# A change to a kernel

A Trainium2 kernel in raw Bass. Each change is traced through the code before it is run; then its result is given, and at the end why.

## The inputs

From the reference program:

~~~python
kernel_name = 'mk_cond_resid_d4_seqx_r8_8c8696'
~~~

The reference program's inputs, by name, type and shape:

~~~text
x: float32 [8, 256, 128]
cond_8: float32 [8, 8]
L0_cond_weight: float32 [8, 128, 128]
L0_cond_mask: float32 [128, 128]
L0_cond_bias: float32 [128]
L1_cond_W_base: float32 [128, 128]
L1_cond_b_base: float32 [128]
L1_cond_As: float32 [8, 16, 128]
L1_cond_Bs: float32 [8, 128, 16]
L2_cond_skill_gate: float32 [8, 128, 512]
L2_cond_skill_up: float32 [8, 128, 512]
L2_cond_skill_down: float32 [8, 512, 128]
L2_cond_shared_gate: float32 [128, 512]
L2_cond_shared_up: float32 [128, 512]
L2_cond_shared_down: float32 [512, 128]
L3_cond_W_up: float32 [8, 256, 128]
L3_cond_b_up: float32 [8, 256]
L3_cond_W_gate: float32 [8, 256, 128]
L3_cond_b_gate: float32 [8, 256]
L3_cond_W_down: float32 [8, 128, 256]
L3_cond_b_down: float32 [8, 128]
~~~

## The kernel

This version passes the check below. Parts that the changes do not touch are left out, as marked.

~~~python
from contextlib import ExitStack
import numpy as np
import concourse.bass as bass
from concourse import mybir
F32 = mybir.dt.float32
F32R = mybir.dt.float32r
I32 = mybir.dt.int32
ALU = mybir.AluOpType
ACT = mybir.ActivationFunctionType
AX_X = mybir.AxisListType.X
P = 128
B, S, D = 8, 256, 128
E = 8
RANK = 16
LORA_SCALE = 32.0 / RANK
I_MOE = 512
H_L3 = 256
TOKENS = B * S
PAIR = 2 * S
PAIRS = B // 2
SLAB = 3 * 256
SLAB_GU = 512
HALVES = I_MOE // 256
SLABS_EXPERTS = E * HALVES
SLABS_L3 = E
SHARED_AT = (SLABS_EXPERTS + SLABS_L3) * SLAB
SLABS = SLABS_EXPERTS + SLABS_L3 + HALVES
MOE_LAYER_SCALE = 1.0 / 12
TBLK = D // RANK
UNITS_SHARED = PAIRS * 4
UNITS_ROUTED = B * 4
PREPS = UNITS_ROUTED + B
R0 = UNITS_SHARED
T0 = UNITS_SHARED + UNITS_ROUTED
W_SLOTS = 4
H_SLOTS = 4
DOWN_LAG = 3
ACC_AT = 2
ACC_BIAS = 2
WARM_UP = 4
GU_DVE = 256
GU_DVE_L3 = 128
DVE_ROUNDS = 2
POOL_SUMS = range(2, 4)
OUT_GROUPS = ((0, 1), (1, 2), (2, 3), (4, 5), (3, 4), (5, 6), (6, 7), (7, 8))
DMA = 16
C_BLOCK = 0
C_DELTA = C_BLOCK + E
C_RANK = C_DELTA + RANK
C_IDENT = C_RANK + E
C_COLS = C_IDENT + P
def build(nc, xT, cond, consts, w_l0, lin, vecs, l0_bias, slabs, outT):
    with ExitStack() as ctx:
        def sb(name, shape, dt=F32):
            return ctx.enter_context(nc.sbuf_tensor(name, shape, dt))
        def bank(name):
            return ctx.enter_context(nc.psum_tensor(name, [P, 512], F32))
        def sem(name):
            return ctx.enter_context(nc.semaphore(name))
        w_all = sb("w_all", [P, SLABS * SLAB])
        x_in = sb("x_in", [P, TOKENS])
        cond_sb = sb("cond_sb", [P, B, E])
        const_sb = sb("const_sb", [P, C_COLS])
        w_l0_sb = sb("w_l0_sb", [P, TBLK, P])
        lin_sb = sb("lin_sb", [P, 4, P])
        bias_row = sb("bias_row", [P, P])
        vec_sb = sb("vec_sb", [P, 2 + 5 * E])
        block_of = const_sb[:, C_BLOCK:C_BLOCK + E]
        delta = const_sb[:, C_DELTA:C_DELTA + RANK]
        rank_e = const_sb[:, C_RANK:C_RANK + E]
        ident = const_sb[:, C_IDENT:C_IDENT + P]
        mask, lora_a, lora_bT, w_baseT = (lin_sb[:, k, :] for k in range(4))
        bias_l0, bias_l1 = vec_sb[:, 0:1], vec_sb[:, 1:2]
        bias_l3 = vec_sb[:, 2:].rearrange("p (k e) -> p k e", e=E)
        cond_blk = sb("cond_blk", [P, B, E])
        cond_row = sb("cond_row", [P, B])
        cond_scaled = sb("cond_scaled", [P, B])
        y_diag = sb("y_diag", [P, B, RANK])
        lora_bw = sb("lora_bw", [P, B, P])
        base_i = sb("base_i", [P, P])
        a_bias_prod = sb("a_bias_prod", [P, P])
        a_bias = sb("a_bias", [P, 1])
        a_bias_y = sb("a_bias_y", [P, B])
# ... lines 84 to 86 left out
        c_b = sb("c_b", [P, B])
        x_res = sb("x_res", [P, TOKENS])
        x_hi = sb("x_hi", [P, TOKENS], F32R)
        x_lo = sb("x_lo", [P, TOKENS], F32R)
        top1 = sb("top1", [P, B])
        shifted = sb("shifted", [P, B, E])
# ... lines 93 to 95 left out
        hit = sb("hit", [P, 2, B, E])
        key = sb("key", [P, B, E])
        first = sb("first", [P, 2, B])
        one_hot = sb("one_hot", [P, 2, B, E])
        rest = sb("rest", [P, B, E])
# ... lines 101 to 110 left out
        sh_hi = sb("sh_hi", [P, HALVES * SLAB], F32R)
        sh_lo = sb("sh_lo", [P, HALVES * SLAB], F32R)
# ... lines 113 to 122 left out
        acc_ps = ctx.enter_context(nc.psum_tensor("acc", [P, 2 * 512], F32))
        spare = [bank("spare0"), bank("spare1")]
        last_gate = [gate_ps[1][:, 0:S], gate_ps[0][:, 0:S]]
        last_up = [up_ps[1][:, 0:S], spare[1][:, 0:S]]
        m_banks = [gate_ps[0], up_ps[0], gate_ps[1], up_ps[1]]
        d_small, d_vecs, d_bias_row, d_lin, d_w_l0, d_w_l0b, d_x, d_experts, d_l3 = (
            sem(n) for n in ("d_small", "d_vecs", "d_bias_row", "d_lin", "d_w_l0", "d_w_l0b", "d_x", "d_experts", "d_l3"))
        d_shared = [sem("d_shared0"), sem("d_shared1")]
        d_out = sem("d_out")
        dve_step, zeros_ready = sem("dve_step"), sem("zeros_ready")
        scaled_ready, bias_prod_ready = sem("scaled_ready"), sem("bias_prod_ready")
        y_ready, bw_ready, bw_ready2 = sem("y_ready"), sem("bw_ready"), sem("bw_ready2")
        w0_sum, lora_sum = sem("w0_sum"), sem("lora_sum")
        w0_ready, r1_ready = sem("w0_ready"), sem("r1_ready")
        m_sum, m_ready = sem("m_sum"), sem("m_ready")
        a_bias_ready, c_sum = sem("a_bias_ready"), sem("c_sum")
        x2_sum, x2_ready, x2_second_ready, x2_hi, x2_lo_first, x2_lo = (
            sem(n) for n in ("x2_sum", "x2_ready", "x2_second_ready", "x2_hi", "x2_lo_first", "x2_lo"))
        shift_ready, exp_ready, table_ready = sem("shift_ready"), sem("exp_ready"), sem("table_ready")
        sh_hi_ready, sh_lo_ready = sem("sh_hi_ready"), sem("sh_lo_ready")
        gate_ready, up_ready = sem("gate_ready"), sem("up_ready")
# ... lines 144 to 146 left out
        acc_read = sem("acc_read")
# ... lines 148 to 152 left out
        def acc(group, n):
            return acc_ps[:, bass.ds((group % 2) * 512, n)]
        def l3_acc(t):
            return (acc(0, S), acc(1, S), spare[0][:, 0:S])[t % 3]
        def slab_of(engine, q):
            return engine.value_load(slab_at[0:1, bass.ds(q, 1)], min_val=0, max_val=SHARED_AT - SLAB)
        def x2_ps(b):
            if b < 2:
                return spare[b][:, 0:S]
            return (acc_ps[:, 512:1024], spare[0], spare[1])[b // 2 - 1][:, (b % 2) * S:(b % 2 + 1) * S]
        def rows(ap, b):
            return ap.unsqueeze(1).to_broadcast([P, b, ap.shape[-1]])
        @block.sync
        def _(sp):
            sp.dma_start(cond_sb[:, :, :], cond.unsqueeze(0).to_broadcast([P, B, E])).then_inc(d_small, DMA)
            sp.dma_start(const_sb[:, :], consts).then_inc(d_small, DMA)
            sp.dma_start(w_l0_sb[:, 0:4, :], w_l0[:, 0:4, :]).then_inc(d_w_l0, DMA)
            sp.dma_start(lin_sb[:, :, :], lin).then_inc(d_lin, DMA)
            sp.dma_start(w_l0_sb[:, 4:8, :], w_l0[:, 4:8, :]).then_inc(d_w_l0b, DMA)
            sp.dma_start(bias_row[:, :], l0_bias.unsqueeze(0).to_broadcast([P, P])).then_inc(d_bias_row, DMA)
            sp.dma_start(vec_sb[:, :], vecs).then_inc(d_vecs, DMA)
            sp.dma_start(x_in[:, :], xT).then_inc(d_x, DMA)
            for k, arrived in enumerate(d_shared):
                at = slice(SHARED_AT + k * SLAB, SHARED_AT + (k + 1) * SLAB)
                sp.dma_start(w_all[:, at], slabs[:, at]).then_inc(arrived, DMA)
            for e in range(E):
                at = slice(e * HALVES * SLAB, (e + 1) * HALVES * SLAB)
                sp.dma_start(w_all[:, at], slabs[:, at]).then_inc(d_experts, DMA)
            for e in range(0, E, 2):
                at = slice((SLABS_EXPERTS + e) * SLAB, (SLABS_EXPERTS + e + 2) * SLAB)
                sp.dma_start(w_all[:, at], slabs[:, at]).then_inc(d_l3, DMA)
            for first_b, after_b in OUT_GROUPS:
                last_b = after_b - 1
                if last_b in POOL_SUMS:
                    sp.wait_ge(summed, last_b - POOL_SUMS[0] + 1)
                else:
                    sp.wait_ge(acc_read, ACC_BIAS + PAIRS + B + last_b + 1)
                at = slice(first_b * S, after_b * S)
                sp.dma_start(outT[:, at], x_in[:, at]).then_inc(d_out, DMA)
            sp.wait_ge(d_out, len(OUT_GROUPS) * DMA)
        @block.tensor
        def _(pe):
            def mm(out, lhsT, rhs, start, stop):
                return nc.tensor.matmul(out, lhsT, rhs, start=start, stop=stop)
            def split_product(out, a_hi, a_lo, b_hi, b_lo, start=True, stop=True):
                mm(out, a_hi, b_hi, start, False)
                mm(out, a_hi, b_lo, False, False)
                return mm(out, a_lo, b_hi, False, stop)
            pe.wait_ge(zeros_ready, 1)
            for _ in range(WARM_UP):
                mm(acc_ps[:, 0:S], zeros[:, 0:P], zeros[:], True, True)
            pe.wait_ge(y_ready, 1)
            for k in range(2):
                pe.wait_ge((d_w_l0, d_w_l0b)[k], DMA)
                for i in range(4):
                    last = mm(spare[k][:, i * P:(i + 1) * P], w_l0_sb[:, 4 * k + i, :],
                              y_diag[:].rearrange("p b t -> p (b t)"), True, True)
                last.then_inc(w0_sum, 1)
                pe.wait_ge((bw_ready, bw_ready2)[k], 1)
                mm(gate_ps[k][:], lora_a, lora_bw[:, 4 * k:4 * k + 4, :].rearrange("p b o -> p (b o)"),
                   True, True).then_inc(lora_sum, 1)
            pe.wait_ge(d_vecs, DMA)
            pe.wait_ge(a_bias_ready, 1)
            mm(acc_ps[:, 0:B], base_i[:], bias_l0.to_broadcast([P, B]), True, False)
            mm(acc_ps[:, 0:B], lora_bT, a_bias_y[:], False, True).then_inc(c_sum, 1)
            def matrix(p):
                pe.wait_ge(r1_ready, p // 2 + 1)
                pe.wait_ge(w0_ready, 2)
                for b in (2 * p, 2 * p + 1):
                    at = (b % 2) * P
                    last = mm(m_banks[p][:, at:at + P], w0_b[:, b, :], r1_b[:, b, :], True, True)
                last.then_inc(m_sum, 1)
            for p in range(3):
                matrix(p)
            pe.wait_ge(d_x, DMA)
            def x2(p):
                pe.wait_ge(m_ready, p + 1)
                if p == 2:
                    pe.wait_ge(x2_ready, 1)
                if p == 3:
                    pe.wait_ge(x2_second_ready, 1)
                for k in range(2):
                    b = 2 * p + k
                    last = mm(x2_ps(b), m_b[:, b, :],
                              x_in[:, b * S:(b + 1) * S], True, True)
                last.then_inc(x2_sum, 1)
            def banks_free(u, first_use):
                if not first_use:
                    pe.wait_ge(act_done, u - 1 if not isinstance(u, int) or u <= T0 + 1 else T0 + 2 * (u - 1 - T0))
                    pe.wait_ge(prod_done, u - 1)
            def shared_up(p, c, first_use=False):
                u = 4 * p + c
                banks_free(u, first_use)
                at = (c // 2) * SLAB + (c % 2) * P
                tok = bass.ds(p * PAIR, PAIR)
                for out, off, done in ((gate_ps[c % 2], 0, gate_ready), (up_ps[c % 2], 256, up_ready)):
                    w = slice(at + off, at + off + P)
                    split_product(out[:], sh_hi[:, w], sh_lo[:, w], x_hi[:, tok], x_lo[:, tok]).then_inc(done, 1)
            def first_shared_up():
                pe.wait_ge(x2_hi, 1)
                parts = ((gate_ps[0], slice(0, P), gate_ready), (up_ps[0], slice(256, 256 + P), up_ready))
                for out, w, _ in parts:
                    mm(out[:], sh_hi[:, w], x_hi[:, 0:PAIR], True, False)
                    mm(out[:], sh_lo[:, w], x_hi[:, 0:PAIR], False, False)
                pe.wait_ge(x2_lo_first, 1)
                for out, w, done in parts:
                    mm(out[:], sh_hi[:, w], x_lo[:, 0:PAIR], False, True).then_inc(done, 1)
            def hidden_split(u):
                pe.wait_ge(h_hi_done, u + 1)
                pe.wait_ge(h_lo_done, u + 1)
            def acc_bank_free(group):
                pe.wait_ge(acc_read, group + 1)
            def shared_down(p, c):
                u = 4 * p + c
# ... lines 267 to 285 left out
            def slab_down(u, q, slot, out, start, stop):
                hidden_split(u)
                pe.wait_ge(wd_hi_done, q + 1)
                pe.wait_ge(wd_lo_done, q + 1)
                for c in range(2):
                    w = slice(SLAB_GU + c * P, SLAB_GU + (c + 1) * P)
                    h = slice(c * S, (c + 1) * S)
                    last = split_product(out, w_hi[:, slot, w], w_lo[:, slot, w],
                                         h_hi[:, slot, h], h_lo[:, slot, h],
                                         start and c == 0, stop and c == 1)
                last.then_inc(down_done, 1)
            def routed_down(b, j):
                if j == 0:
                    acc_bank_free(PAIRS + b)
                slab_down(R0 + 4 * b + j, 4 * b + j, j, acc(b, S), j == 0, j == 3)
            x2(0)
            matrix(3)
            x2(1)
            for c in range(4):
                pe.wait_ge(sh_hi_ready, c // 2 + 1)
                pe.wait_ge(sh_lo_ready, c // 2 + 1)
                if c < 2:
                    pe.wait_ge(m_ready, 2 * (c + 1))
                if c == 0:
# ... lines 310 to 316 left out
            with pe.Fori(1, PAIRS) as p:
                pe.wait_ge(x2_hi, p + 1)
                pe.wait_ge(x2_lo, p)
                for c in range(4):
# ... lines 321 to 353 left out
            def last_down():
                t = B - 1
                pe.wait_ge(acc_read, ACC_BIAS + PAIRS + B + t - 2)
                pe.wait_ge(wd_hi_done, PREPS)
                pe.wait_ge(wd_lo_done, PREPS)
                for c in range(2):
                    pe.wait_ge(h_hi_done, T0 + t + 1 + c)
                    pe.wait_ge(h_lo_done, T0 + t + 1 + c)
                    w = slice(SLAB_GU + c * P, SLAB_GU + (c + 1) * P)
                    h = slice(c * S, (c + 1) * S)
                    last = split_product(l3_acc(t), w_hi[:, t % 4, w], w_lo[:, t % 4, w],
                                         h_hi[:, t % 4, h], h_lo[:, t % 4, h], c == 0, c == 1)
                last.then_inc(down_done, 1)
# ... lines 367 to 379 left out
            last_down()
        @block.scalar
        def _(act):
            act.wait_ge(shift_ready, 1)
            nc.scalar.activation(expd[:], shifted[:], ACT.Exp).then_inc(exp_ready, 1)
            nc.scalar.activation(table_first[:, 0:1], cond_sb[:, 0, 0:1], ACT.Gelu_apprx_tanh)
            def round_shared(k):
                act.wait_ge(d_shared[k], DMA)
                at = slice(k * SLAB, (k + 1) * SLAB)
                nc.scalar.activation(sh_hi[:, at], w_all[:, SHARED_AT + k * SLAB:SHARED_AT + (k + 1) * SLAB],
                                     ACT.Copy).then_inc(sh_hi_ready, 1)
            def x2(p):
                act.wait_ge(x2_sum, p + 1)
                act.wait_ge(acc_read, ACC_BIAS)
                for b in (2 * p, 2 * p + 1) if p else (0,):
                    last = nc.scalar.activation(x_res[:, b * S:(b + 1) * S], x2_ps(b),
                                                ACT.Identity, bias=c_b[:, b:b + 1])
                last.then_inc(x2_ready, 1)
                act.wait_ge(x2_ready, p + 1)
                if p == 0:
                    act.wait_ge(x2_second_ready, 1)
                at = slice(p * PAIR, (p + 1) * PAIR)
                nc.scalar.activation(x_hi[:, at], x_res[:, at], ACT.Copy).then_inc(x2_hi, 1)
            round_shared(0)
            x2(0)
            round_shared(1)
            x2(1)
            def gelu(u, k):
                act.wait_ge(gate_ready, u + 1)
                if not (isinstance(u, int) and u < 2):
                    act.wait_ge(prod_done, u - 1)
                nc.scalar.activation(h_act[:, k, :], gate_ps[k][:], ACT.Gelu_apprx_tanh).then_inc(act_done, 1)
            def round_h(u, slot):
                act.wait_ge(prod_done, u + 1)
                if not (isinstance(u, int) and u < H_SLOTS):
                    act.wait_ge(down_done, u + 1 - H_SLOTS)
                nc.scalar.activation(h_hi[:, slot, :], h_full[:, slot, :], ACT.Copy).then_inc(h_hi_done, 1)
            def round_gate_up(q):
# ... lines 418 to 463 left out
            def add_bias(t):
                act.wait_ge(down_done, T0 + t + 1)
                act.wait_ge(acc_read, ACC_BIAS + PAIRS + B + t)
                nc.scalar.activation(x_in[:, t * S:(t + 1) * S], l3_acc(t), ACT.Identity,
                                     bias=bias_b[:, 4, t:t + 1]).then_inc(acc_read, 1)
# ... lines 469 to 495 left out
            add_bias(3)
            act.wait_ge(down_done, u + 1 - H_SLOTS)
            for c in range(2):
                act.wait_ge(prod_done, u + 1 + c)
                h = slice(c * S, (c + 1) * S)
                nc.scalar.activation(h_hi[:, t % 4, h], h_full[:, t % 4, h], ACT.Copy).then_inc(h_hi_done, 1)
        @block.gpsimd
        def _(pool):
            pool.wait_ge(scaled_ready, 1)
            pool.wait_ge(d_lin, DMA)
            nc.gpsimd.tensor_tensor(lora_bw[:, 4:8], rows(lora_bT, 4),
                                    cond_scaled[:, 4:8].unsqueeze(2).to_broadcast([P, 4, P]),
                                    ALU.mult).then_inc(bw_ready2, 1)
            for k in range(HALVES):
                pool.wait_ge(d_shared[k], DMA)
                at = slice(k * SLAB, (k + 1) * SLAB)
                pool.wait_ge(sh_hi_ready, k + 1)
                nc.gpsimd.tensor_tensor(sh_lo[:, at], w_all[:, SHARED_AT + k * SLAB:SHARED_AT + (k + 1) * SLAB],
                                        sh_hi[:, at].bitcast(F32), ALU.subtract).then_inc(sh_lo_ready, 1)
            for p in range(1, PAIRS):
                pool.wait_ge(x2_hi, p + 1)
                at = slice(p * PAIR, (p + 1) * PAIR)
                nc.gpsimd.tensor_tensor(x_lo[:, at], x_res[:, at], x_hi[:, at].bitcast(F32),
                                        ALU.subtract).then_inc(x2_lo, 1)
            pool.wait_ge(table_ready, 1)
            pool.wait_ge(d_vecs, DMA)
# ... lines 522 to 524 left out
            def lo_down(q, slot):
                at = pool.value_load(slab_at[0:1, bass.ds(q, 1)], min_val=0, max_val=SHARED_AT - SLAB)
                pool.wait_ge(wd_hi_done, q + 1)
                nc.gpsimd.tensor_tensor(w_lo[:, slot, SLAB_GU:], w_all[:, bass.ds(at + SLAB_GU, SLAB - SLAB_GU)],
                                        w_hi[:, slot, SLAB_GU:].bitcast(F32), ALU.subtract).then_inc(wd_lo_done, 1)
# ... lines 530 to 556 left out
            def add_residual(t):
                pool.wait_ge(acc_read, ACC_BIAS + PAIRS + B + t + 1)
                at = slice(t * S, (t + 1) * S)
                nc.gpsimd.tensor_tensor(x_in[:, at], x_in[:, at], x_res[:, at], ALU.add).then_inc(summed, 1)
# ... lines 561 to 570 left out
        def _(dve):
            V = nc.vector
            steps = [0]
            def then(ins):
                steps[0] += 1
                ins.then_inc(dve_step, 1)
                dve.wait_ge(dve_step, steps[0])
            def over_e(ap):
                return ap.unsqueeze(2).to_broadcast([P, B, E])
            def choose():
                then(V.tensor_tensor(hit[:, 0], cond_sb[:], over_e(top1[:]), ALU.is_equal))
                then(V.tensor_tensor(key[:], hit[:, 0], rows(rank_e, B), ALU.mult))
                then(V.tensor_reduce(first[:, 0], key[:], AX_X, ALU.max))
                then(V.tensor_tensor(one_hot[:, 0], rows(rank_e, B), over_e(first[:, 0]), ALU.is_equal))
            def choose_second():
                then(V.scalar_tensor_tensor(rest[:], one_hot[:, 0], -3.0e38, cond_sb[:], ALU.mult, ALU.add))
                then(V.tensor_reduce(top2[:], rest[:], AX_X, ALU.max))
                then(V.tensor_tensor(hit[:, 1], rest[:], over_e(top2[:]), ALU.is_equal))
                then(V.tensor_tensor(key[:], hit[:, 1], rows(rank_e, B), ALU.mult))
                then(V.tensor_reduce(first[:, 1], key[:], AX_X, ALU.max))
                then(V.tensor_tensor(one_hot[:, 1], rows(rank_e, B), over_e(first[:, 1]), ALU.is_equal))
            def weigh():
                dve.wait_ge(exp_ready, 1)
                then(V.tensor_reduce(exp_sum[:], expd[:], AX_X, ALU.add))
                then(V.reciprocal(exp_sum[:], exp_sum[:]))
                then(V.tensor_tensor(probs[:], expd[:], over_e(exp_sum[:]), ALU.mult))
                then(V.tensor_tensor(picked[:].rearrange("p k b e -> p k (b e)"),
                                     one_hot[:].rearrange("p k b e -> p k (b e)"),
                                     rows(probs[:].rearrange("p b e -> p (b e)"), 2), ALU.mult))
                then(V.tensor_reduce(w_pick[:], picked[:], AX_X, ALU.add))
            def normalise():
# ... lines 602 to 605 left out
                then(V.scalar_tensor_tensor(w_route[:].rearrange("p (b k) -> p k b", k=2), w_norm[:],
                                            MOE_LAYER_SCALE, w_part[:], ALU.mult, ALU.add))
            def tabulate():
                table = slab_at[0:1, 0:UNITS_ROUTED].rearrange("p (b k h) -> p k b h", k=2, h=HALVES)
                for k in range(2):
                    for h in range(HALVES):
                        V.tensor_scalar(table[:, k, :, h], first[0:1, k], -float(HALVES * SLAB),
                                        float((E * HALVES + h) * SLAB), ALU.mult, ALU.add)
                V.tensor_scalar(slab_at[0:1, UNITS_ROUTED:], first[0:1, 0], -float(SLAB),
                                float((SLABS_EXPERTS + E) * SLAB), ALU.mult, ALU.add).then_inc(table_ready, 1)
            def choose_biases():
                then(V.tensor_reduce(bias_b[:], bias_prod[:], AX_X, ALU.add))
            V.memset(zeros[:], 0.0).then_inc(zeros_ready, 1)
            dve.wait_ge(d_small, 2 * DMA)
            then(V.tensor_tensor(cond_blk[:], cond_sb[:], rows(block_of, B), ALU.mult))
            then(V.tensor_reduce(cond_row[:], cond_blk[:], AX_X, ALU.add))
            V.tensor_tensor(y_diag[:], cond_row[:].unsqueeze(2).to_broadcast([P, B, RANK]),
                            rows(delta, B), ALU.mult).then_inc(y_ready, 1)
            V.tensor_scalar(cond_scaled[:], cond_row[:], LORA_SCALE, None, ALU.mult).then_inc(scaled_ready, 1)
            then(V.tensor_reduce(top1[:], cond_sb[:], AX_X, ALU.max))
            V.tensor_tensor(shifted[:], cond_sb[:], over_e(top1[:]), ALU.subtract).then_inc(shift_ready, 1)
            choose()
            dve.wait_ge(d_lin, DMA)
            dve.wait_ge(scaled_ready, 1)
            V.tensor_tensor(lora_bw[:, 0:4], rows(lora_bT, 4),
                            cond_scaled[:, 0:4].unsqueeze(2).to_broadcast([P, 4, P]),
                            ALU.mult).then_inc(bw_ready, 1)
            V.tensor_tensor(base_i[:], ident, w_baseT, ALU.add)
            dve.wait_ge(d_bias_row, DMA)
            then(V.tensor_tensor(a_bias_prod[:], lora_a, bias_row[:], ALU.mult))
            then(V.tensor_reduce(a_bias[:], a_bias_prod[:], AX_X, ALU.add))
            V.tensor_scalar(a_bias_y[:], cond_scaled[:], a_bias[:], None, ALU.mult).then_inc(a_bias_ready, 1)
            for k in range(2):
                dve.wait_ge(w0_sum, k + 1)
                kk = slice(4 * k, 4 * k + 4)
                V.tensor_tensor(
                    w0_b[:].rearrange("o b (k t) -> o k b t", t=RANK)[:, kk],
                    spare[k][:].rearrange("o (k b t) -> o k b t", k=4, t=RANK),
                    mask.rearrange("o (k t) -> o k t", t=RANK)[:, kk].unsqueeze(2).to_broadcast([P, 4, B, RANK]),
                    ALU.mult).then_inc(w0_ready, 1)
                dve.wait_ge(lora_sum, k + 1)
                V.tensor_tensor(r1_b[:, 4 * k:4 * k + 4, :], gate_ps[k][:].rearrange("c (b o) -> c b o", b=4),
                                rows(base_i[:], 4), ALU.add).then_inc(r1_ready, 1)
            dve.wait_ge(r1_ready, 2)
            dve.wait_ge(d_vecs, DMA)
            dve.wait_ge(c_sum, 1)
            V.tensor_scalar(c_b[:], acc_ps[:, 0:B], bias_l1, None, ALU.add).then_inc(acc_read, ACC_BIAS)
            for k in range(PAIRS):
                dve.wait_ge(m_sum, k + 1)
                bb = slice(2 * k, 2 * k + 2)
                V.tensor_tensor(m_b[:, bb, :],
                                m_banks[k][:, 0:2 * P].rearrange("c (b o) -> c b o", b=2),
                                r1_b[:, bb, :], ALU.add).then_inc(m_ready, 1)
                if k == 1:
                    dve.wait_ge(x2_sum, 1)
                    V.tensor_scalar(x_res[:, S:2 * S], x2_ps(1), c_b[:, 1:2], None,
                                    ALU.add).then_inc(x2_second_ready, 1)
                if k == 2:
                    dve.wait_ge(x2_hi, 1)
                    V.tensor_tensor(x_lo[:, 0:PAIR], x_res[:, 0:PAIR], x_hi[:, 0:PAIR].bitcast(F32),
                                    ALU.subtract).then_inc(x2_lo_first, 1)
            choose_second()
            tabulate()
            def lo_h(u, slot):
                dve.wait_ge(h_hi_done, u + 1)
                V.tensor_tensor(h_lo[:, slot, :], h_full[:, slot, :], h_hi[:, slot, :].bitcast(F32),
                                ALU.subtract).then_inc(h_lo_done, 1)
            def full_slot_free(u):
                if not (isinstance(u, int) and u < H_SLOTS):
                    dve.wait_ge(h_lo_done, u + 1 - H_SLOTS)
            def product(u, slot, weight=None):
                k = slot % 2
                full_slot_free(u)
                dve.wait_ge(act_done, u + 1)
                dve.wait_ge(up_ready, u + 1)
                if weight is None:
                    ins = V.tensor_tensor(h_full[:, slot, :], h_act[:, k, :], up_ps[k][:], ALU.mult)
                else:
                    ins = V.scalar_tensor_tensor(h_full[:, slot, :], h_act[:, k, :], weight, up_ps[k][:],
                                                 ALU.mult, ALU.mult)
                ins.then_inc(prod_done, 1)
# ... lines 687 to 691 left out
            def round_x3(b):
                dve.wait_ge(acc_read, ACC_BIAS + PAIRS + b + 1)
                at = bass.ds(b * S, S)
                V.tensor_copy(x_hi[:, at], x_res[:, at]).then_inc(x3_hi, 1)
            def lo_gate_up(q, slot, at=None, split=GU_DVE):
                if at is None:
                    at = slab_of(dve, q)
                dve.wait_ge(gu_hi_done, q + 1)
                V.tensor_tensor(w_lo[:, slot, 0:split], w_all[:, bass.ds(at, split)],
                                w_hi[:, slot, 0:split].bitcast(F32), ALU.subtract).then_inc(gu_lo_done, 1)
            product(0, 0)
            weigh()
            for c in range(1, 4):
                product(c, c)
                lo_h(c - 1, c - 1)
            def shared_pair(p, last):
                for c in range(4):
                    u = 4 * p + c
                    product(u, c)
                    lo_h(u - 1, (c - 1) % 4)
                    if last and c == 0:
                        normalise()
                    if last and c == 3:
                        dve.wait_ge(bias_prod_ready, 5)
                        choose_biases()
                    if c == ACC_AT:
                        add_acc(p - 1, PAIR, 4 * p)
                    if last and c >= 1:
                        lo_gate_up(c - 1, c - 1)
# ... lines 721 to 748 left out
            def l3_slab(q):
                if q not in l3_at:
                    l3_at[q] = slab_of(dve, q)
                return l3_at[q]
            def finish(t):
                dve.wait_ge(down_done, T0 + t + 1)
                at = slice(t * S, (t + 1) * S)
                V.scalar_tensor_tensor(x_in[:, at], l3_acc(t), bias_b[:, 4, t:t + 1], x_res[:, at],
                                       ALU.add, ALU.add).then_inc(acc_read, 1)
# ... lines 758 to 787 left out
            for c in range(2):
# ... lines 789 to 793 left out
                if c == 0:
                    lo_h(u - 1, (u - 1) % 4)
            dve.wait_ge(acc_read, ACC_BIAS + PAIRS + B + 4)
            finish(4)
            for c in range(2):
                dve.wait_ge(h_hi_done, u + 1 + c)
                h = slice(c * S, (c + 1) * S)
                V.tensor_tensor(h_lo[:, t % 4, h], h_full[:, t % 4, h], h_hi[:, t % 4, h].bitcast(F32),
                                ALU.subtract).then_inc(h_lo_done, 1)
            for t in range(5, B):
                finish(t)
def constants():
    p = np.arange(P)
    c = np.zeros((P, C_COLS), np.float32)
    c[:, C_BLOCK:C_BLOCK + E] = p[:, None] // RANK == np.arange(E)
    c[:, C_DELTA:C_DELTA + RANK] = p[:, None] % RANK == np.arange(RANK)
    c[:, C_RANK:C_RANK + E] = E - np.arange(E)
    c[:, C_IDENT:] = np.eye(P)
    return c
def kernel(x, cond_8, L0_cond_weight, L0_cond_mask, L0_cond_bias, L1_cond_W_base, L1_cond_b_base,
           L1_cond_As, L1_cond_Bs, L2_cond_skill_gate, L2_cond_skill_up, L2_cond_skill_down,
           L2_cond_shared_gate, L2_cond_shared_up, L2_cond_shared_down, L3_cond_W_up, L3_cond_b_up,
           L3_cond_W_gate, L3_cond_b_gate, L3_cond_W_down, L3_cond_b_down):
    import concourse.bacc as bacc
    from concourse.bass_utils import run_bass_kernel_spmd
    a = np.asarray
    cat = np.concatenate
    def moe_slabs(gate, up, down):
        n = gate.shape[0]
        cols = [w.reshape(n, D, HALVES, 256).transpose(1, 0, 2, 3) for w in (gate, up)]
        rows = down.reshape(n, HALVES, 2, P, D).transpose(3, 0, 1, 2, 4).reshape(P, n, HALVES, 2 * D)
        return cat([*cols, rows], axis=3).reshape(P, n * HALVES * SLAB)
    up3, gate3 = (a(w).transpose(2, 0, 1) for w in (L3_cond_W_up, L3_cond_W_gate))
    down3 = a(L3_cond_W_down).transpose(2, 0, 1).reshape(2, P, E, D).transpose(1, 2, 0, 3).reshape(P, E, 2 * D)
    slabs = cat([
        moe_slabs(a(L2_cond_skill_gate), a(L2_cond_skill_up), a(L2_cond_skill_down)),
        cat([up3, gate3, down3], axis=2).reshape(P, E * SLAB),
        moe_slabs(a(L2_cond_shared_gate)[None], a(L2_cond_shared_up)[None], a(L2_cond_shared_down)[None]),
    ], axis=1)
    w_l0 = a(L0_cond_weight).reshape(E, D, TBLK, RANK).transpose(0, 3, 2, 1).reshape(P, TBLK, D)
    lin = np.stack([a(L0_cond_mask), a(L1_cond_As).reshape(P, D),
                    a(L1_cond_Bs).transpose(0, 2, 1).reshape(P, D), a(L1_cond_W_base).T], axis=1)
    chunks = [a(v).reshape(E, 2, P).transpose(2, 1, 0).reshape(P, 2 * E) for v in (L3_cond_b_up, L3_cond_b_gate)]
    vecs = cat([a(L0_cond_bias)[:, None], a(L1_cond_b_base)[:, None], *chunks, a(L3_cond_b_down).T], axis=1)
    data = {
        "xT": a(x).transpose(2, 0, 1).reshape(P, TOKENS), "cond": a(cond_8), "consts": constants(),
        "w_l0": w_l0, "lin": lin, "vecs": vecs, "l0_bias": a(L0_cond_bias), "slabs": slabs,
    }
    data = {k: np.ascontiguousarray(v) for k, v in data.items()}
    nc = bacc.Bacc("TRN2", target_bir_lowering=False, num_devices=1)
    args = {k: nc.dram_tensor(k, v.shape, F32, kind="ExternalInput").ap() for k, v in data.items()}
    outT = nc.dram_tensor("outT", (P, TOKENS), F32, kind="ExternalOutput").ap()
    build(nc, outT=outT, **args)
    r = run_bass_kernel_spmd(nc, [data], core_ids=[0])
    got = r.results[0]["outT"]
    return np.ascontiguousarray(got.reshape(P, B, S).transpose(1, 2, 0))
~~~

## The check

Each version is built for the chip and then run in the instruction-level simulator with its race detector on. The run must end, and the outputs must be finite and agree with the reference within bounds. A version can fail by a data race, a semaphore race, a deadlock, NaN or inf, wrong values, a read of memory that it has not written, or a refusal by the build. The simulator fills memory that was never written with NaN and refuses most reads of bytes that still belong to an earlier tile.

## Change 1, to the kernel above

~~~diff
--- before.py
+++ after.py
@@ -44,12 +44,12 @@
 POOL_SUMS = range(2, 4)
 OUT_GROUPS = ((0, 1), (1, 2), (2, 3), (4, 5), (3, 4), (5, 6), (6, 7), (7, 8))
 DMA = 16
-C_BLOCK = 0
-C_DELTA = C_BLOCK + E
-C_RANK = C_DELTA + RANK
-C_IDENT = C_RANK + E
-C_COLS = C_IDENT + P
-def build(nc, xT, cond, consts, w_l0, lin, vecs, l0_bias, slabs, outT):
+C_COND = 0
+C_ROW = C_COND + B * E
+C_DIAG = C_ROW + B
+C_RANK = C_DIAG + B * RANK
+C_COLS = C_RANK + E
+def build(nc, xT, cond, w_l0, lin, vecs, l0_bias, slabs, outT):
     with ExitStack() as ctx:
         def sb(name, shape, dt=F32):
             return ctx.enter_context(nc.sbuf_tensor(name, shape, dt))
@@ -59,23 +59,19 @@
             return ctx.enter_context(nc.semaphore(name))
         w_all = sb("w_all", [P, SLABS * SLAB])
         x_in = sb("x_in", [P, TOKENS])
-        cond_sb = sb("cond_sb", [P, B, E])
-        const_sb = sb("const_sb", [P, C_COLS])
+        cond_all = sb("cond_all", [P, C_COLS])
         w_l0_sb = sb("w_l0_sb", [P, TBLK, P])
-        lin_sb = sb("lin_sb", [P, 4, P])
+        lin_sb = sb("lin_sb", [P, 5, P])
         bias_row = sb("bias_row", [P, P])
         vec_sb = sb("vec_sb", [P, 2 + 5 * E])
-        block_of = const_sb[:, C_BLOCK:C_BLOCK + E]
-        delta = const_sb[:, C_DELTA:C_DELTA + RANK]
-        rank_e = const_sb[:, C_RANK:C_RANK + E]
-        ident = const_sb[:, C_IDENT:C_IDENT + P]
-        mask, lora_a, lora_bT, w_baseT = (lin_sb[:, k, :] for k in range(4))
+        cond_sb = cond_all[:, C_COND:C_ROW].rearrange("p (b e) -> p b e", e=E)
+        cond_row = cond_all[:, C_ROW:C_DIAG]
+        y_diag = cond_all[:, C_DIAG:C_RANK]
+        rank_e = cond_all[:, C_RANK:C_COLS]
+        mask, lora_a, lora_bT, w_baseT, ident = (lin_sb[:, k, :] for k in range(5))
         bias_l0, bias_l1 = vec_sb[:, 0:1], vec_sb[:, 1:2]
         bias_l3 = vec_sb[:, 2:].rearrange("p (k e) -> p k e", e=E)
-        cond_blk = sb("cond_blk", [P, B, E])
-        cond_row = sb("cond_row", [P, B])
         cond_scaled = sb("cond_scaled", [P, B])
-        y_diag = sb("y_diag", [P, B, RANK])
         lora_bw = sb("lora_bw", [P, B, P])
         base_i = sb("base_i", [P, P])
         a_bias_prod = sb("a_bias_prod", [P, P])
@@ -125,19 +121,20 @@
         last_gate = [gate_ps[1][:, 0:S], gate_ps[0][:, 0:S]]
         last_up = [up_ps[1][:, 0:S], spare[1][:, 0:S]]
         m_banks = [gate_ps[0], up_ps[0], gate_ps[1], up_ps[1]]
-        d_small, d_vecs, d_bias_row, d_lin, d_w_l0, d_w_l0b, d_x, d_experts, d_l3 = (
-            sem(n) for n in ("d_small", "d_vecs", "d_bias_row", "d_lin", "d_w_l0", "d_w_l0b", "d_x", "d_experts", "d_l3"))
+        d_cond, d_vecs, d_bias_row, d_lin, d_w_l0, d_w_l0b, d_x, d_experts, d_l3 = (
+            sem(n) for n in ("d_cond", "d_vecs", "d_bias_row", "d_lin", "d_w_l0", "d_w_l0b", "d_x", "d_experts", "d_l3"))
         d_shared = [sem("d_shared0"), sem("d_shared1")]
         d_out = sem("d_out")
         dve_step, zeros_ready = sem("dve_step"), sem("zeros_ready")
         scaled_ready, bias_prod_ready = sem("scaled_ready"), sem("bias_prod_ready")
-        y_ready, bw_ready, bw_ready2 = sem("y_ready"), sem("bw_ready"), sem("bw_ready2")
+        bw_ready, bw_ready2, base_ready = sem("bw_ready"), sem("bw_ready2"), sem("base_ready")
+        pool_step = sem("pool_step")
         w0_sum, lora_sum = sem("w0_sum"), sem("lora_sum")
         w0_ready, r1_ready = sem("w0_ready"), sem("r1_ready")
         m_sum, m_ready = sem("m_sum"), sem("m_ready")
         a_bias_ready, c_sum = sem("a_bias_ready"), sem("c_sum")
-        x2_sum, x2_ready, x2_second_ready, x2_hi, x2_lo_first, x2_lo = (
-            sem(n) for n in ("x2_sum", "x2_ready", "x2_second_ready", "x2_hi", "x2_lo_first", "x2_lo"))
+        x2_sum, x2_ready, x2_first_ready, x2_hi, x2_lo_first, x2_lo = (
+            sem(n) for n in ("x2_sum", "x2_ready", "x2_first_ready", "x2_hi", "x2_lo_first", "x2_lo"))
         shift_ready, exp_ready, table_ready = sem("shift_ready"), sem("exp_ready"), sem("table_ready")
         sh_hi_ready, sh_lo_ready = sem("sh_hi_ready"), sem("sh_lo_ready")
         gate_ready, up_ready = sem("gate_ready"), sem("up_ready")
@@ -164,13 +161,8 @@
             return ap.unsqueeze(1).to_broadcast([P, b, ap.shape[-1]])
         @block.sync
         def _(sp):
-            sp.dma_start(cond_sb[:, :, :], cond.unsqueeze(0).to_broadcast([P, B, E])).then_inc(d_small, DMA)
-            sp.dma_start(const_sb[:, :], consts).then_inc(d_small, DMA)
             sp.dma_start(w_l0_sb[:, 0:4, :], w_l0[:, 0:4, :]).then_inc(d_w_l0, DMA)
-            sp.dma_start(lin_sb[:, :, :], lin).then_inc(d_lin, DMA)
             sp.dma_start(w_l0_sb[:, 4:8, :], w_l0[:, 4:8, :]).then_inc(d_w_l0b, DMA)
-            sp.dma_start(bias_row[:, :], l0_bias.unsqueeze(0).to_broadcast([P, P])).then_inc(d_bias_row, DMA)
-            sp.dma_start(vec_sb[:, :], vecs).then_inc(d_vecs, DMA)
             sp.dma_start(x_in[:, :], xT).then_inc(d_x, DMA)
             for k, arrived in enumerate(d_shared):
                 at = slice(SHARED_AT + k * SLAB, SHARED_AT + (k + 1) * SLAB)
@@ -201,20 +193,17 @@
             pe.wait_ge(zeros_ready, 1)
             for _ in range(WARM_UP):
                 mm(acc_ps[:, 0:S], zeros[:, 0:P], zeros[:], True, True)
-            pe.wait_ge(y_ready, 1)
+            pe.wait_ge(d_cond, DMA)
             for k in range(2):
                 pe.wait_ge((d_w_l0, d_w_l0b)[k], DMA)
                 for i in range(4):
                     last = mm(spare[k][:, i * P:(i + 1) * P], w_l0_sb[:, 4 * k + i, :],
-                              y_diag[:].rearrange("p b t -> p (b t)"), True, True)
+                              y_diag, True, True)
                 last.then_inc(w0_sum, 1)
+            for k in range(2):
                 pe.wait_ge((bw_ready, bw_ready2)[k], 1)
                 mm(gate_ps[k][:], lora_a, lora_bw[:, 4 * k:4 * k + 4, :].rearrange("p b o -> p (b o)"),
                    True, True).then_inc(lora_sum, 1)
-            pe.wait_ge(d_vecs, DMA)
-            pe.wait_ge(a_bias_ready, 1)
-            mm(acc_ps[:, 0:B], base_i[:], bias_l0.to_broadcast([P, B]), True, False)
-            mm(acc_ps[:, 0:B], lora_bT, a_bias_y[:], False, True).then_inc(c_sum, 1)
             def matrix(p):
                 pe.wait_ge(r1_ready, p // 2 + 1)
                 pe.wait_ge(w0_ready, 2)
@@ -222,15 +211,19 @@
                     at = (b % 2) * P
                     last = mm(m_banks[p][:, at:at + P], w0_b[:, b, :], r1_b[:, b, :], True, True)
                 last.then_inc(m_sum, 1)
-            for p in range(3):
-                matrix(p)
+            matrix(0)
+            matrix(1)
+            pe.wait_ge(d_vecs, DMA)
+            pe.wait_ge(base_ready, 1)
+            pe.wait_ge(a_bias_ready, 1)
+            mm(acc_ps[:, 0:B], base_i[:], bias_l0.to_broadcast([P, B]), True, False)
+            mm(acc_ps[:, 0:B], lora_bT, a_bias_y[:], False, True).then_inc(c_sum, 1)
             pe.wait_ge(d_x, DMA)
             def x2(p):
                 pe.wait_ge(m_ready, p + 1)
-                if p == 2:
-                    pe.wait_ge(x2_ready, 1)
-                if p == 3:
-                    pe.wait_ge(x2_second_ready, 1)
+                if p >= 2:
+                    pe.wait_ge(x2_first_ready, p - 1)
+                    pe.wait_ge(x2_hi, 1)
                 for k in range(2):
                     b = 2 * p + k
                     last = mm(x2_ps(b), m_b[:, b, :],
@@ -253,10 +246,12 @@
                 parts = ((gate_ps[0], slice(0, P), gate_ready), (up_ps[0], slice(256, 256 + P), up_ready))
                 for out, w, _ in parts:
                     mm(out[:], sh_hi[:, w], x_hi[:, 0:PAIR], True, False)
-                    mm(out[:], sh_lo[:, w], x_hi[:, 0:PAIR], False, False)
                 pe.wait_ge(x2_lo_first, 1)
+                for out, w, _ in parts:
+                    mm(out[:], sh_hi[:, w], x_lo[:, 0:PAIR], False, False)
+                pe.wait_ge(sh_lo_ready, 1)
                 for out, w, done in parts:
-                    mm(out[:], sh_hi[:, w], x_lo[:, 0:PAIR], False, True).then_inc(done, 1)
+                    mm(out[:], sh_lo[:, w], x_hi[:, 0:PAIR], False, True).then_inc(done, 1)
             def hidden_split(u):
                 pe.wait_ge(h_hi_done, u + 1)
                 pe.wait_ge(h_lo_done, u + 1)
@@ -299,11 +294,13 @@
                     acc_bank_free(PAIRS + b)
                 slab_down(R0 + 4 * b + j, 4 * b + j, j, acc(b, S), j == 0, j == 3)
             x2(0)
+            matrix(2)
             matrix(3)
             x2(1)
             for c in range(4):
                 pe.wait_ge(sh_hi_ready, c // 2 + 1)
-                pe.wait_ge(sh_lo_ready, c // 2 + 1)
+                if c > 0:
+                    pe.wait_ge(sh_lo_ready, c // 2 + 1)
                 if c < 2:
                     pe.wait_ge(m_ready, 2 * (c + 1))
                 if c == 0:
@@ -380,8 +377,17 @@
             last_down()
         @block.scalar
         def _(act):
+            act.dma_start(cond_all[:, :], cond).then_inc(d_cond, DMA)
+            act.dma_start(lin_sb[:, :, :], lin).then_inc(d_lin, DMA)
+            act.dma_start(bias_row[:, :], l0_bias.unsqueeze(0).to_broadcast([P, P])).then_inc(d_bias_row, DMA)
+            act.dma_start(vec_sb[:, :], vecs).then_inc(d_vecs, DMA)
             act.wait_ge(shift_ready, 1)
             nc.scalar.activation(expd[:], shifted[:], ACT.Exp).then_inc(exp_ready, 1)
+            act.wait_ge(d_lin, DMA)
+            act.wait_ge(scaled_ready, 1)
+            for b in range(4, B):
+                last = nc.scalar.activation(lora_bw[:, b], lora_bT, ACT.Identity, scale=cond_scaled[:, b:b + 1])
+            last.then_inc(bw_ready2, 1)
             nc.scalar.activation(table_first[:, 0:1], cond_sb[:, 0, 0:1], ACT.Gelu_apprx_tanh)
             def round_shared(k):
                 act.wait_ge(d_shared[k], DMA)
@@ -391,17 +397,22 @@
             def x2(p):
                 act.wait_ge(x2_sum, p + 1)
                 act.wait_ge(acc_read, ACC_BIAS)
-                for b in (2 * p, 2 * p + 1) if p else (0,):
+                for b in (2 * p, 2 * p + 1):
                     last = nc.scalar.activation(x_res[:, b * S:(b + 1) * S], x2_ps(b),
                                                 ACT.Identity, bias=c_b[:, b:b + 1])
                 last.then_inc(x2_ready, 1)
-                act.wait_ge(x2_ready, p + 1)
-                if p == 0:
-                    act.wait_ge(x2_second_ready, 1)
+                act.wait_ge(x2_ready, p)
                 at = slice(p * PAIR, (p + 1) * PAIR)
                 nc.scalar.activation(x_hi[:, at], x_res[:, at], ACT.Copy).then_inc(x2_hi, 1)
+            def first_x2():
+                act.wait_ge(x2_sum, 1)
+                act.wait_ge(acc_read, ACC_BIAS)
+                for b in range(2):
+                    last = nc.scalar.activation(x_hi[:, b * S:(b + 1) * S], x2_ps(b),
+                                                ACT.Identity, bias=c_b[:, b:b + 1])
+                last.then_inc(x2_hi, 1)
             round_shared(0)
-            x2(0)
+            first_x2()
             round_shared(1)
             x2(1)
             def gelu(u, k):
@@ -501,11 +512,10 @@
                 nc.scalar.activation(h_hi[:, t % 4, h], h_full[:, t % 4, h], ACT.Copy).then_inc(h_hi_done, 1)
         @block.gpsimd
         def _(pool):
-            pool.wait_ge(scaled_ready, 1)
             pool.wait_ge(d_lin, DMA)
-            nc.gpsimd.tensor_tensor(lora_bw[:, 4:8], rows(lora_bT, 4),
-                                    cond_scaled[:, 4:8].unsqueeze(2).to_broadcast([P, 4, P]),
-                                    ALU.mult).then_inc(bw_ready2, 1)
+            nc.gpsimd.tensor_tensor(base_i[:], ident, w_baseT, ALU.add).then_inc(base_ready, 1)
+            pool.wait_ge(d_bias_row, DMA)
+            nc.gpsimd.tensor_tensor(a_bias_prod[:], lora_a, bias_row[:], ALU.mult).then_inc(pool_step, 1)
             for k in range(HALVES):
                 pool.wait_ge(d_shared[k], DMA)
                 at = slice(k * SLAB, (k + 1) * SLAB)
@@ -578,12 +588,12 @@
             def over_e(ap):
                 return ap.unsqueeze(2).to_broadcast([P, B, E])
             def choose():
-                then(V.tensor_tensor(hit[:, 0], cond_sb[:], over_e(top1[:]), ALU.is_equal))
+                then(V.tensor_tensor(hit[:, 0], cond_sb, over_e(top1[:]), ALU.is_equal))
                 then(V.tensor_tensor(key[:], hit[:, 0], rows(rank_e, B), ALU.mult))
                 then(V.tensor_reduce(first[:, 0], key[:], AX_X, ALU.max))
                 then(V.tensor_tensor(one_hot[:, 0], rows(rank_e, B), over_e(first[:, 0]), ALU.is_equal))
             def choose_second():
-                then(V.scalar_tensor_tensor(rest[:], one_hot[:, 0], -3.0e38, cond_sb[:], ALU.mult, ALU.add))
+                then(V.scalar_tensor_tensor(rest[:], one_hot[:, 0], -3.0e38, cond_sb, ALU.mult, ALU.add))
                 then(V.tensor_reduce(top2[:], rest[:], AX_X, ALU.max))
                 then(V.tensor_tensor(hit[:, 1], rest[:], over_e(top2[:]), ALU.is_equal))
                 then(V.tensor_tensor(key[:], hit[:, 1], rows(rank_e, B), ALU.mult))
@@ -616,25 +626,15 @@
             def choose_biases():
                 then(V.tensor_reduce(bias_b[:], bias_prod[:], AX_X, ALU.add))
             V.memset(zeros[:], 0.0).then_inc(zeros_ready, 1)
-            dve.wait_ge(d_small, 2 * DMA)
-            then(V.tensor_tensor(cond_blk[:], cond_sb[:], rows(block_of, B), ALU.mult))
-            then(V.tensor_reduce(cond_row[:], cond_blk[:], AX_X, ALU.add))
-            V.tensor_tensor(y_diag[:], cond_row[:].unsqueeze(2).to_broadcast([P, B, RANK]),
-                            rows(delta, B), ALU.mult).then_inc(y_ready, 1)
-            V.tensor_scalar(cond_scaled[:], cond_row[:], LORA_SCALE, None, ALU.mult).then_inc(scaled_ready, 1)
-            then(V.tensor_reduce(top1[:], cond_sb[:], AX_X, ALU.max))
-            V.tensor_tensor(shifted[:], cond_sb[:], over_e(top1[:]), ALU.subtract).then_inc(shift_ready, 1)
-            choose()
+            dve.wait_ge(d_cond, DMA)
+            V.tensor_scalar(cond_scaled[:], cond_row, LORA_SCALE, None, ALU.mult).then_inc(scaled_ready, 1)
+            then(V.tensor_reduce(top1[:], cond_sb, AX_X, ALU.max))
+            V.tensor_tensor(shifted[:], cond_sb, over_e(top1[:]), ALU.subtract).then_inc(shift_ready, 1)
             dve.wait_ge(d_lin, DMA)
             dve.wait_ge(scaled_ready, 1)
             V.tensor_tensor(lora_bw[:, 0:4], rows(lora_bT, 4),
                             cond_scaled[:, 0:4].unsqueeze(2).to_broadcast([P, 4, P]),
                             ALU.mult).then_inc(bw_ready, 1)
-            V.tensor_tensor(base_i[:], ident, w_baseT, ALU.add)
-            dve.wait_ge(d_bias_row, DMA)
-            then(V.tensor_tensor(a_bias_prod[:], lora_a, bias_row[:], ALU.mult))
-            then(V.tensor_reduce(a_bias[:], a_bias_prod[:], AX_X, ALU.add))
-            V.tensor_scalar(a_bias_y[:], cond_scaled[:], a_bias[:], None, ALU.mult).then_inc(a_bias_ready, 1)
             for k in range(2):
                 dve.wait_ge(w0_sum, k + 1)
                 kk = slice(4 * k, 4 * k + 4)
@@ -643,29 +643,37 @@
                     spare[k][:].rearrange("o (k b t) -> o k b t", k=4, t=RANK),
                     mask.rearrange("o (k t) -> o k t", t=RANK)[:, kk].unsqueeze(2).to_broadcast([P, 4, B, RANK]),
                     ALU.mult).then_inc(w0_ready, 1)
+            dve.wait_ge(pool_step, 1)
+            then(V.tensor_reduce(a_bias[:], a_bias_prod[:], AX_X, ALU.add))
+            V.tensor_scalar(a_bias_y[:], cond_scaled[:], a_bias[:], None, ALU.mult).then_inc(a_bias_ready, 1)
+            dve.wait_ge(base_ready, 1)
+            for k in range(2):
                 dve.wait_ge(lora_sum, k + 1)
                 V.tensor_tensor(r1_b[:, 4 * k:4 * k + 4, :], gate_ps[k][:].rearrange("c (b o) -> c b o", b=4),
                                 rows(base_i[:], 4), ALU.add).then_inc(r1_ready, 1)
             dve.wait_ge(r1_ready, 2)
-            dve.wait_ge(d_vecs, DMA)
-            dve.wait_ge(c_sum, 1)
-            V.tensor_scalar(c_b[:], acc_ps[:, 0:B], bias_l1, None, ALU.add).then_inc(acc_read, ACC_BIAS)
-            for k in range(PAIRS):
+            def combine(k):
                 dve.wait_ge(m_sum, k + 1)
                 bb = slice(2 * k, 2 * k + 2)
                 V.tensor_tensor(m_b[:, bb, :],
                                 m_banks[k][:, 0:2 * P].rearrange("c (b o) -> c b o", b=2),
                                 r1_b[:, bb, :], ALU.add).then_inc(m_ready, 1)
-                if k == 1:
-                    dve.wait_ge(x2_sum, 1)
-                    V.tensor_scalar(x_res[:, S:2 * S], x2_ps(1), c_b[:, 1:2], None,
-                                    ALU.add).then_inc(x2_second_ready, 1)
-                if k == 2:
-                    dve.wait_ge(x2_hi, 1)
-                    V.tensor_tensor(x_lo[:, 0:PAIR], x_res[:, 0:PAIR], x_hi[:, 0:PAIR].bitcast(F32),
-                                    ALU.subtract).then_inc(x2_lo_first, 1)
-            choose_second()
-            tabulate()
+            combine(0)
+            combine(1)
+            dve.wait_ge(d_vecs, DMA)
+            dve.wait_ge(c_sum, 1)
+            V.tensor_scalar(c_b[:], acc_ps[:, 0:B], bias_l1, None, ALU.add).then_inc(acc_read, ACC_BIAS)
+            dve.wait_ge(acc_read, ACC_BIAS)
+            dve.wait_ge(x2_sum, 1)
+            for b in range(2):
+                V.tensor_scalar(x_res[:, b * S:(b + 1) * S], x2_ps(b), c_b[:, b:b + 1], None,
+                                ALU.add).then_inc(x2_first_ready, 1)
+            combine(2)
+            dve.wait_ge(x2_hi, 1)
+            dve.wait_ge(x2_first_ready, 2)
+            V.tensor_tensor(x_lo[:, 0:PAIR], x_res[:, 0:PAIR], x_hi[:, 0:PAIR].bitcast(F32),
+                            ALU.subtract).then_inc(x2_lo_first, 1)
+            combine(3)
             def lo_h(u, slot):
                 dve.wait_ge(h_hi_done, u + 1)
                 V.tensor_tensor(h_lo[:, slot, :], h_full[:, slot, :], h_hi[:, slot, :].bitcast(F32),
@@ -700,10 +708,16 @@
                 V.tensor_tensor(w_lo[:, slot, 0:split], w_all[:, bass.ds(at, split)],
                                 w_hi[:, slot, 0:split].bitcast(F32), ALU.subtract).then_inc(gu_lo_done, 1)
             product(0, 0)
-            weigh()
+            choose()
             for c in range(1, 4):
                 product(c, c)
                 lo_h(c - 1, c - 1)
+                if c == 1:
+                    choose_second()
+                if c == 2:
+                    tabulate()
+                if c == 3:
+                    weigh()
             def shared_pair(p, last):
                 for c in range(4):
                     u = 4 * p + c
@@ -802,13 +816,15 @@
                                 ALU.subtract).then_inc(h_lo_done, 1)
             for t in range(5, B):
                 finish(t)
-def constants():
+def cond_layout(cond):
     p = np.arange(P)
     c = np.zeros((P, C_COLS), np.float32)
-    c[:, C_BLOCK:C_BLOCK + E] = p[:, None] // RANK == np.arange(E)
-    c[:, C_DELTA:C_DELTA + RANK] = p[:, None] % RANK == np.arange(RANK)
-    c[:, C_RANK:C_RANK + E] = E - np.arange(E)
-    c[:, C_IDENT:] = np.eye(P)
+    c[:, C_COND:C_ROW] = cond.reshape(1, B * E)
+    c[:, C_ROW:C_DIAG] = cond.T[p // RANK]
+    diag = c[:, C_DIAG:C_RANK].reshape(P, B, RANK)
+    diag[p, :, p % RANK] = cond.T[p // RANK]
+    c[:, C_DIAG:C_RANK] = diag.reshape(P, B * RANK)
+    c[:, C_RANK:] = E - np.arange(E)
     return c
 def kernel(x, cond_8, L0_cond_weight, L0_cond_mask, L0_cond_bias, L1_cond_W_base, L1_cond_b_base,
            L1_cond_As, L1_cond_Bs, L2_cond_skill_gate, L2_cond_skill_up, L2_cond_skill_down,
@@ -832,11 +848,12 @@
     ], axis=1)
     w_l0 = a(L0_cond_weight).reshape(E, D, TBLK, RANK).transpose(0, 3, 2, 1).reshape(P, TBLK, D)
     lin = np.stack([a(L0_cond_mask), a(L1_cond_As).reshape(P, D),
-                    a(L1_cond_Bs).transpose(0, 2, 1).reshape(P, D), a(L1_cond_W_base).T], axis=1)
+                    a(L1_cond_Bs).transpose(0, 2, 1).reshape(P, D), a(L1_cond_W_base).T,
+                    np.eye(P, dtype=np.float32)], axis=1)
     chunks = [a(v).reshape(E, 2, P).transpose(2, 1, 0).reshape(P, 2 * E) for v in (L3_cond_b_up, L3_cond_b_gate)]
     vecs = cat([a(L0_cond_bias)[:, None], a(L1_cond_b_base)[:, None], *chunks, a(L3_cond_b_down).T], axis=1)
     data = {
-        "xT": a(x).transpose(2, 0, 1).reshape(P, TOKENS), "cond": a(cond_8), "consts": constants(),
+        "xT": a(x).transpose(2, 0, 1).reshape(P, TOKENS), "cond": cond_layout(a(cond_8)),
         "w_l0": w_l0, "lin": lin, "vecs": vecs, "l0_bias": a(L0_cond_bias), "slabs": slabs,
     }
     data = {k: np.ascontiguousarray(v) for k, v in data.items()}
~~~

### Trace

1. Hunks in order.
- Constants: C_COND 0, C_ROW 64, C_DIAG 72, C_RANK 200, C_COLS 208; `consts` argument removed.
- Buffers: `cond_all` [128,208] holds `cond_sb`, `cond_row`, `y_diag`, `rank_e`; `lin_sb` gains `ident` as slice 4.
- Semaphores: `d_small`→`d_cond`, `y_ready` gone, `base_ready` and `pool_step` new, `x2_second_ready`→`x2_first_ready`.
- SP: four small DMAs removed.
- PE: waits `d_cond`; LoRA matmuls in their own loop; `c_sum` matmuls move after `matrix(1)`; new `x2` waits; `first_shared_up` reordered; `matrix(2)` after `x2(0)`; `sh_lo_ready` wait skipped at c == 0.
- ACT: issues four DMAs; writes `lora_bw[:, 4:8]`; `first_x2` reads `x2_ps(0)`, `x2_ps(1)`, writes `x_hi`.
- Pool: writes `base_i`, `a_bias_prod`.
- DVE: prelude shortened; `combine(k)`; reads `x2_ps(0)`, `x2_ps(1)` into `x_res`; routing calls move later.
- Host: `cond_layout`, identity stacked into `lin`.

2. Host layout. The old `cond_row[p,b]` was the sum over e of `cond[b,e]` times (p//16 == e), which is `cond[b, p//16]`; `cond.T[p // RANK]` has shape [128,8] and that value. In `diag[p, :, p % RANK]` the two index arrays are split by a slice, so the target is [128,8], and `y_diag[p,b,t]` equals `cond_row[p,b]` at t = p%16, zero elsewhere. The write-back line makes view or copy irrelevant. Width is 8·16 = 128 columns, as the matmul had before. Values agree.

3. Readers of `cond_all` and the moved DMAs. One DMA, `then_inc(d_cond, DMA)`; PE and DVE each wait for 16. ACT reads `cond_sb[:, 0, 0:1]` after `act.wait_ge(shift_ready, 1)`, which DVE raises after its `d_cond` wait. `d_lin`: ACT, Pool and DVE wait directly; PE reads `lora_a` after `bw_ready`, raised behind DVE's `d_lin` wait. `d_vecs`: PE, Pool and DVE wait. Plain fp32 DMAs from the ACT queue are legal. All covered.

4. `lora_bw[:, 4:8]` on ACT. `scale=cond_scaled[:, b:b + 1]` is a [128,1] pointer operand, read after `scaled_ready` ≥ 1. Four writes b = 4..7 to disjoint slices, the increment on the last; ScalarE's queue is strict FIFO. DVE writes only `lora_bw[:, 0:4]`. No overlap between engines.

5. `base_i`, `a_bias_prod` on Pool. All operands are SBUF, so GpSimd may touch them. The two instructions write different buffers and neither reads the other's output. `base_i` readers: PE after `pe.wait_ge(base_ready, 1)`, DVE after `dve.wait_ge(base_ready, 1)`. `a_bias_prod` is read after `dve.wait_ge(pool_step, 1)`. The removed Pool waits (`scaled_ready`) belonged to the removed `lora_bw` write.

6. Banks of `matrix`. `matrix(0)` writes `gate_ps[0]` after `r1_ready` ≥ 1, raised by the DVE read of `gate_ps[0]`. `matrix(1)` writes `up_ps[0]`, not used before. `matrix(2)` writes `gate_ps[1]` after `r1_ready` ≥ 2. `combine(k)` waits `m_sum` k+1 and follows `dve.wait_ge(r1_ready, 2)`. `x2(0)` overwrites `spare[0]`, `spare[1]`; their DVE reads raised `w0_ready` to 2, which PE awaited in `matrix(0)`. Ordered.

7. Is there a wait cycle? DVE: `combine(0)`, `combine(1)` need `m_sum` 1, 2, which need `r1_ready` 1 and `w0_ready` 2, raised earlier. `c_sum` needs `a_bias_ready`, raised before the r1 loop. `x2_sum` 1 needs `m_ready` 1. `combine(2)` needs `matrix(2)`, issued after `x2(0)`. Then DVE waits `x2_hi` 1 from `first_x2`, which needs `x2_sum` 1, `acc_read` 2 and `d_shared[0]`; none depends on later DVE work. `combine(3)` needs `matrix(3)`, issued before `x2(1)`, whose wait is `m_ready` 2. `first_shared_up` waits `x2_lo_first`, raised before `combine(3)`. No cycle in the printed lines.

8. ACT counts. `first_x2` raises `x2_hi` to 1 and not `x2_ready`. `x2(1)` raises `x2_ready` to 1 and waits for p = 1; p = 3 raises it to 3 and waits for 3. `x2_hi` reaches p+1 after `x2(p)`, as Pool's `wait_ge(x2_hi, p + 1)` expects. Consistent.

9. Who reads `spare[0]` and `spare[1]` after `x2(0)`? For b < 2, `x2_ps(b)` is `spare[b][:, 0:S]`, all 128 partitions. ACT:
`act.wait_ge(x2_sum, 1)`, `act.wait_ge(acc_read, ACC_BIAS)`, then `activation(x_hi[...], x2_ps(b), ...)` for b = 0, 1.
DVE:
`dve.wait_ge(acc_read, ACC_BIAS)`, `dve.wait_ge(x2_sum, 1)`, then `V.tensor_scalar(x_res[...], x2_ps(b), ...)` for b = 0, 1.
Both engines are released by the same two conditions, `x2_sum` = 1 and `acc_read` = 2. Does anything order the two pairs of reads? ACT has no wait on `x2_first_ready`; the old `act.wait_ge(x2_second_ready, 1)` is removed. ACT's earlier wait, `d_shared[0]`, is a DMA count. DVE's `dve.wait_ge(x2_hi, 1)` stands after its reads and after `combine(2)`. So ACT's read of `spare[0]` and DVE's read of `spare[0]` are unordered, and likewise for `spare[1]`. In the old code ACT read only b = 0 (`if p else (0,)`) and DVE only `x2_ps(1)`: one engine per bank. The Trainium skill, "PSUM — Partial Sum Buffer", states that any two engines on one bank and quadrant at once raise `PSUM_COLLISION`, a ScalarE read against a VectorE read included, and that colliding readers mostly get wrong data. This is a PSUM bank conflict with no ordering on any path, and both start with b = 0.

10. Later overwrites of `spare`. `x2(2)` writes b = 4, 5 into `spare[0]` after `x2_first_ready` ≥ 1 (DVE's read of `spare[0]`) and `x2_hi` ≥ 1 (both ACT reads). `x2(3)` writes `spare[1]` after `x2_first_ready` ≥ 2. VectorE's queue is strict FIFO, so count 1 belongs to b = 0. `x2(1)` writes `acc_ps[:, 512:1024]`, the other bank from the `c_b` read. These are guarded.

11. `first_shared_up`. Each bank gets start, middle, stop: `sh_hi·x_hi`, `sh_hi·x_lo` after `x2_lo_first`, `sh_lo·x_hi` after `pe.wait_ge(sh_lo_ready, 1)`, which replaces the wait skipped at c == 0. Two different banks, so neither start clears the other's bits. `m_ready` ≥ 2 frees `gate_ps[0]` and `up_ps[0]`. `x_lo` = `x_res` − `x_hi` is computed after `x2_hi` 1 and `x2_first_ready` 2, so any rounding difference lands in `x_lo`. The c ≥ 1 body is left out (lines 310 to 316).

12. Moved routing. `choose` uses `top1` from the prelude; `choose_second` (c = 1) follows it; `tabulate` (c = 2) reads `first[:, 1]`, behind a `then` wait; `weigh` (c = 3) follows both one-hots and waits `exp_ready`. `normalise` comes later in `shared_pair`. Pool's `table_ready` wait follows its `x2_lo` loop; `product(2, 2)` needs unit 2 of pair 0, and the places of `x2(2)`, `x2(3)` on PE and ACT are in lines left out, as is ACT's wait on `table_ready`. Nothing printed forms a cycle.

13. Weighing. Layout, DMA waits, counts and overwrites close on quoted lines. The one open fault is step 9: ScalarE and VectorE read the same two PSUM banks with no semaphore between them, a gap that exists on every schedule and comes early in the run, before anything in the left-out parts. The remaining doubt is whether the detector counts read against read; the skill's rule does. The forecast is a PSUM bank conflict on `spare[0]`, reported as a data race.

Verdict before the run: it fails with a data race (chance of passing: 17 in 100).

### Result

The version failed with a data race.

~~~text
PsumBankConflict: PSUM bank conflict (core 0): Activation READ(spare0) and the earlier DVE READ(spare0) both use PSUM bank 6, partitions 0-31, and nothing orders them: the earlier instruction is DVE instruction #15 and engine Activation is only synchronized with DVE instructions through #14.
Prior Instruction I-2297 : DVE TensorScalarPtr wait:S[x2_sum]>=1 out=[dt.float32@x_res_set:[[2048, 128], [1, 256]]] in=[dt.float32@spare0_set:[[512, 128], [1, 256]], dt.float32@c_b_set:[[8, 128], [1, 1]]] op0=AluOpType.add reverse0=False op1=AluOpType.bypass reverse1=False apply_transpose=False is_tensor_scalar_addr=False is_scalar_tensor_tensor=False is_tensor_tensor_scan=False negate_second_output=False  update:S[x2_first_ready]++1
Current Instruction I-859 : ACT Activation wait:S[acc_read]>=2 out=[dt.float32r@x_hi_set:[[2048, 128], [1, 256]]] in=[dt.float32@spare0_set:[[512, 128], [1, 256]], dt.float32@c_b_set:[[8, 128], [1, 1]], 1, 0] func=ActivationFunctionType.Identity 
~~~

## Trying a fix

Step 9 found it: DVE #15 is the `x_res` read of `spare0`, and Activation, synchronized only through #14, reads bank 6 for `x_hi`. A repair must go back to one engine per bank or order both bank pairs. Moving DVE's existing `x2_hi` wait before its reads does so while `x_hi` still comes straight from PSUM.

~~~diff
--- before.py
+++ after.py
@@ -666,9 +666,9 @@
             dve.wait_ge(acc_read, ACC_BIAS)
             dve.wait_ge(x2_sum, 1)
+            dve.wait_ge(x2_hi, 1)
             for b in range(2):
                 V.tensor_scalar(x_res[:, b * S:(b + 1) * S], x2_ps(b), c_b[:, b:b + 1], None,
                                 ALU.add).then_inc(x2_first_ready, 1)
             combine(2)
-            dve.wait_ge(x2_hi, 1)
             dve.wait_ge(x2_first_ready, 2)
             V.tensor_tensor(x_lo[:, 0:PAIR], x_res[:, 0:PAIR], x_hi[:, 0:PAIR].bitcast(F32),
~~~

`x2_hi` rises to 1 after ACT's second read, so both DVE reads follow both ACT reads. ACT needs `shift_ready`, `d_lin`, `scaled_ready`, `d_shared[0]`, `x2_sum` 1 and `acc_read` 2, all obtainable before DVE's new waiting place, so no cycle arises. The next `x2_hi` increment comes from ACT in order. No count changes. What remains is a second fault hidden by the first, perhaps around the moved routing or the left-out lines. Chance of passing: 85 in 100.

The patched version passed the check.

The run confirms that DVE's two reads, placed behind ACT's two, pass the check; the patched version was not run on a chip. The patch cures the conflict with more order than needed: DVE's read of `spare[0]` needs only ACT's read of it, yet waits for ACT's read of `spare[1]` too. It gives up any overlap of the two pairs and holds `combine(2)` behind `x2_hi`. A wait on `x2_first_ready` in `first_x2` is another place.

## Why change 1 failed

The deciding rule comes from the Trainium skill, "PSUM — Partial Sum Buffer": two engines that access one bank × quadrant at the same time collide, read against read included. A shared wait on the producing matmuls does not separate the readers. Before the change each bank of this first pair had one reader: ACT read only `x2_ps(0)` and DVE only `x2_ps(1)`.

On a chip, overlapping reads raise `PSUM_COLLISION` and mostly return wrong data; both engines are released by the same semaphores, though the overlap was not run.

The trace in hindsight. Step 9 decided it, and its finding holds. Step 1 miscounts: the diff removes five DMAs from SP (`cond_sb`, `const_sb`, `lin_sb`, `bias_row`, `vec_sb`), not four; ACT issues four because `cond_sb` and `const_sb` give way to the single `cond_all` load. The slip does not touch the fault. Steps 8, 11 and 12 leaned on left-out lines (the later `x2` calls, the c ≥ 1 body, ACT's use of the table); the patched version leaves those parts unchanged and passes. The message settles step 13's doubt: the detector counts a read against a read. The message names only the `spare0` conflict; the patched version orders the `spare[1]` one of step 9 with the same `dve.wait_ge(x2_hi, 1)`.

To carry over. When a change lets another engine access a PSUM bank × quadrant, list the accesses of each engine there, reads included, and check that a semaphore orders them, in either direction. A shared wait on the producer does not order two readers, and ScalarE and VectorE reads of one bank × quadrant collide when they overlap in time, even at different addresses.
